# A change to a kernel

A Trainium2 kernel in Tile. Each change is traced through the code before it is run; then its result is given, and at the end why.

## The inputs

The reference program's inputs, by name, type and shape:

~~~text
L0_attn_x: float32 [32, 256, 128]
L0_attn_Wq: float32 [128, 128]
L0_attn_bq: float32 [128]
L0_attn_Wk: float32 [128, 128]
L0_attn_bk: float32 [128]
L0_attn_Wv: float32 [128, 128]
L0_attn_bv: float32 [128]
L0_attn_Wo: float32 [128, 128]
L0_attn_bo: float32 [128]
L0_ffn_w1_w: float32 [512, 128]
L0_ffn_w1_s: float32 [512]
L0_ffn_w2_w: float32 [512, 128]
L0_ffn_w2_s: float32 [512]
L0_ffn_h1_w: float32 [512, 512]
L0_ffn_h1_s: float32 [512]
L0_ffn_h2_w: float32 [512, 512]
L0_ffn_h2_s: float32 [512]
L0_ffn_w3_w: float32 [128, 512]
L0_ffn_w3_s: float32 [128]
~~~

## The kernel

This version passes the check below.

~~~python
from contextlib import ExitStack
import concourse.bass as bass
import concourse.tile as tile
from concourse import mybir
from concourse.masks import make_identity
from concourse._compat import with_exitstack
F32 = mybir.dt.float32
F32R = mybir.dt.float32r
BF16 = mybir.dt.bfloat16
I32 = mybir.dt.int32
AF = mybir.ActivationFunctionType
ALU = mybir.AluOpType
AX = mybir.AxisListType
PSUM = bass.MemoryType.PSUM
P = 128
B, T, D = 32, 256, 128
H, HD = 16, 8
W = 8
PAIRING, ROWS1, ROWS2 = 2, 62, 64
G, C = 4, 4
LEAD = 3
VHEAD = HD + 1
VSLOT = 3 * VHEAD
VCOLS = H // 2 * VSLOT + 32 + VHEAD - VSLOT
HID = 512
KC = HID // P
NPAIR = B // 2
TOK = 2 * T
NT = TOK // P
BIG = -(2.0**100)
EPS = 1e-5
class InOrder:
    def __init__(self, tc, engine):
        self.tc, self.engine = tc, engine
    def __getattr__(self, name):
        call = getattr(self.engine, name)
        return lambda *args, **kw: self.tc.keep_in_program_order(call(*args, **kw))
@with_exitstack
def tile_attn_ffn(
    ctx: ExitStack,
    tc: tile.TileContext,
    x: bass.AP,
    wqT: bass.AP,
    wkT: bass.AP,
    wvT: bass.AP,
    woT: bass.AP,
    bq: bass.AP,
    bk: bass.AP,
    bv: bass.AP,
    bo: bass.AP,
    w1T: bass.AP,
    w2T: bass.AP,
    h1T: bass.AP,
    h2T: bass.AP,
    w3T: bass.AP,
    s1: bass.AP,
    s2: bass.AP,
    sh1: bass.AP,
    sh2: bass.AP,
    s3: bass.AP,
    out: bass.AP,
):
    nc = tc.nc
    pe, vec, act, sp = (InOrder(tc, e) for e in (nc.tensor, nc.vector, nc.scalar, nc.sync))
    const = ctx.enter_context(tc.tile_pool(name="const", bufs=1))
    xv = x.rearrange("(n t p) d -> n p t d", t=NT, p=P)
    ov = out.rearrange("(n t p) d -> n p t d", t=NT, p=P)
    enter = ctx.enter_context
    xin = [const.tile([P, NT, D], F32, name=f"x{i}") for i in range(4)]
    x1s = [const.tile([P, NT, D], F32, name=f"x1_{i}") for i in range(3)]
    stats = enter(tc.tile_pool(name="stats", bufs=3))
    xtp = enter(tc.tile_pool(name="xtp", bufs=1))
    hlp = enter(tc.tile_pool(name="hlp", bufs=1))
    mp = enter(tc.tile_pool(name="mp", bufs=2))
    def load_x(n):
        t = xin[n % 4]
        sp.dma_start(out=t, in_=xv[n])
        return t
    xs = {0: load_x(0)}
    qs = [const.tile([P, W, TOK], F32R, name=f"qs{i}") for i in range(2)]
    ks = [const.tile([P, W, TOK], F32R, name=f"ks{i}") for i in range(2)]
    vec.memset(qs[0].bitcast(F32), 0.0)
    ident = const.tile([P, P], F32, name="ident")
    make_identity(nc, ident)
    half = const.tile([P, NT], F32, name="half")
    nc.gpsimd.memset(half, -0.5)
    nc.gpsimd.memset(ks[0].bitcast(F32), 0.0)
    ident_b = const.tile([P, P], BF16, name="ident_b")
    nothing = const.tile([P, 1], F32, name="nothing")
    wq_sb = const.tile([P, D], F32, name="wq_sb")
    wk_sb = const.tile([P, D], F32, name="wk_sb")
    bq_sb = const.tile([P, 1], F32, name="bq_sb")
    bk_sb = const.tile([P, 1], F32, name="bk_sb")
    wv_sb = const.tile([P, D], F32, name="wv_sb")
    bv_sb = const.tile([P, D], F32, name="bv_sb")
    wo_sb = const.tile([P, D], F32, name="wo_sb")
    bo_sb = const.tile([P, D], F32, name="bo_sb")
    tri_q = const.tile([P, P], BF16, name="tri_q")
    sctx = ctx.enter_context(ExitStack())
    setup = sctx.enter_context(tc.tile_pool(name="setup", bufs=1))
    raws = []
    for src, w_bias, bias, nm, eng in (
        (wqT, bq_sb, bq, "q", act), (wkT, bk_sb, bk, "k", sp),
    ):
        raw = setup.tile([P, D], F32, name=f"raw{nm}")
        eng.dma_start(out=raw, in_=src)
        raws.append(raw)
        for p in range(2):
            eng.dma_start(
                out=w_bias[64 * p : 64 * p + 64, :],
                in_=bias.rearrange("(f p) d e -> p d e f", p=2)[p],
            )
    def prepare(func):
        act.activation(nothing, half[:, 0:1], func)
    prepare(AF.Identity)
    act.dma_start(out=wv_sb, in_=wvT)
    act.dma_start(out=bv_sb, in_=bv.to_broadcast([P, D]))
    act.dma_start(out=bo_sb, in_=bo.to_broadcast([P, D]))
    for a in range(G):
        act.dma_start(
            out=wo_sb[C * HD * a : C * HD * (a + 1), :],
            in_=woT[:, :, a, :].rearrange("c d o -> (c d) o"),
        )
    for raw, dst in zip(raws, (wq_sb, wk_sb)):
        vec.tensor_copy(
            dst.rearrange("i (p d g) -> i p d g", p=2, g=W),
            raw.rearrange("i (g p d) -> i p d g", p=2, g=W),
        )
    vec.tensor_scalar(wq_sb, wq_sb, HD**-0.5, None, ALU.mult)
    vec.tensor_scalar(bq_sb, bq_sb, HD**-0.5, None, ALU.mult)
    def constants(step, one, value, lo, hi, nm):
        t = setup.tile([4, TOK], F32, name=nm)
        nc.gpsimd.iota(
            t, pattern=[[0, 2], [step, T]], base=0, channel_multiplier=0,
            allow_small_or_imprecise_dtypes=True,
        )
        nc.gpsimd.affine_select(
            out=t, in_=t, pattern=[[0, TOK]], base=1, channel_multiplier=-1,
            compare_op=ALU.is_ge, fill=0.0,
        )
        nc.gpsimd.affine_select(
            out=t, in_=t, pattern=[[0, TOK]], base=-one, channel_multiplier=1,
            compare_op=ALU.not_equal, fill=1.0,
        )
        u = setup.tile([4, TOK], F32, name=nm + "_mask")
        nc.gpsimd.memset(u, value)
        nc.gpsimd.affine_select(
            out=u, in_=u, pattern=[[0, 2], [1, T]], base=2 * P - lo, channel_multiplier=-P,
            compare_op=ALU.is_ge, fill=0.0,
        )
        nc.gpsimd.affine_select(
            out=u, in_=u, pattern=[[0, 2], [-1, T]], base=hi - 2 * P, channel_multiplier=P,
            compare_op=ALU.is_ge, fill=0.0,
        )
        nc.gpsimd.tensor_tensor(t, t, u, ALU.add)
        return t
    ones = setup.tile([2, TOK], F32, name="ones")
    nc.gpsimd.memset(ones, 1.0)
    const_rows = {
        "q": constants(-1, 0, 1.0, 0, 63, "qconst"),
        "k": constants(1, 1, BIG, 64, 127, "kconst"),
    }
    def stack_rows(dst, r, rows, eng):
        for p in range(2):
            eng.dma_start(
                out=dst.bitcast(F32)[64 * p + r : 64 * p + r + 2, :, :],
                in_=rows.unsqueeze(1).to_broadcast([2, W, TOK]),
            )
    def stack_constants(dst, nm, eng):
        for e in range(2):
            stack_rows(dst, W * e, const_rows[nm][2 * e : 2 * e + 2, :], eng)
    make_identity(nc, ident_b)
    nc.gpsimd.memset(tri_q, 0.0)
    nc.gpsimd.affine_select(
        out=tri_q, in_=tri_q, pattern=[[-1, P]], base=0, channel_multiplier=1,
        compare_op=ALU.is_ge, fill=BIG,
    )
    vaug = []
    for i in range(2):
        t = const.tile([P, NT, VCOLS], F32, name=f"vaug{i}")
        nc.gpsimd.memset(t, 0.0)
        for e in range(2):
            at = 2 * e * VHEAD + HD
            nc.gpsimd.memset(t[:, :, at : H // 2 * VSLOT : VSLOT], 1.0)
        vaug.append(t)
    layers = (
        ("w1", w1T, 1, HID), ("w2", w2T, 1, HID), ("h1", h1T, KC, HID), ("h2", h2T, KC, HID),
        ("w3", w3T, KC, D),
    )
    near = {
        nm: const.tile([P, k, o], F32R, name=f"{nm}_near") for nm, _, k, o in layers
    }
    sc = {}
    for nm in ("s1", "s2", "sh1", "sh2"):
        sc[nm] = const.tile([P, KC], F32, name=nm)
    sc["s3"] = const.tile([P, 1], F32, name="s3")
    def load_layers(pool):
        got = {}
        for nm, src, k, o in layers:
            got[nm] = pool.tile([P, k, o], F32, name=f"{nm}_sb")
            sp.dma_start(out=got[nm], in_=src.rearrange("(k p) o -> p k o", p=P))
        return got
    def load_scales():
        for dst, src in (
            (sc["s1"], s1), (sc["s2"], s2), (sc["sh1"], sh1), (sc["sh2"], sh2),
            (sc["s3"], s3.rearrange("o d -> d o")),
        ):
            sp.dma_start(out=dst, in_=src)
    def layernorm(y, dst, nm):
        st = stats.tile([P, NT, 6], F32, name=f"st{nm}", tag="st")
        mv = stats.tile([P, NT, 2], F32, name=f"mv{nm}", tag="mv")
        rs = stats.tile([P, NT], F32, name=f"rs{nm}", tag="rs")
        for t in range(NT):
            vec.bn_stats(st[:, t, :], y[:, t, :])
        for t in range(NT):
            vec.bn_aggr(mv[:, t, :], st[:, t, :])
        vec.tensor_scalar(rs, mv[:, :, 1], EPS, None, ALU.add)
        nc.gpsimd.tensor_tensor(rs, rs, half, ALU.pow)
        yield
        for t in range(NT):
            vec.tensor_scalar(
                dst[:, t, :], y[:, t, :], mv[:, t, 0:1], rs[:, t : t + 1], ALU.subtract, ALU.mult
            )
    ps_s = enter(tc.tile_pool(name="ps_s", bufs=3, space=PSUM))
    ps_w = enter(tc.tile_pool(name="ps_w", bufs=2, space=PSUM))
    def work(nm):
        return ps_w.tile([P, 512], F32, name=nm, tag="work")
    def two(nm):
        return ps_s.tile([P, 2, 512], F32, name=nm, tag="s")
    pairs = {}
    def halves(n, ps, bias, nm):
        pool = setup if n == 1 else hlp
        hi = pool.tile([P, TOK], F32R, name=f"{nm}hi_{n}", tag=f"{nm}hi")
        act.activation(hi, ps, AF.Identity, bias=bias)
        lo = pool.tile([P, TOK], F32R, name=f"{nm}lo_{n}", tag=f"{nm}lo")
        vec.scalar_tensor_tensor(
            lo, ps, bias, hi.bitcast(F32), ALU.add, ALU.subtract
        )
        return hi, lo
    def stack(n, nm, eng=sp):
        for r, part in {
            "q": ((0, 0), (1, 0), (2, 1), (3, 1)), "k": ((0, 0), (2, 0), (1, 1), (3, 1))
        }[nm]:
            eng.dma_start(
                out=pairs[n][nm][PAIRING + r :: W, :, :].bitcast(F32),
                in_=pairs[n][nm + "s"][part].bitcast(F32),
            )
    def project(n):
        xn = xs[n]
        if n + 1 < NPAIR:
            xs[n + 1] = load_x(n + 1)
        pt = work(f"pxT_{n}")
        for t in range(NT):
            pe.transpose(pt[:, t * P : (t + 1) * P], xn[:, t, :], ident)
        xT = xtp.tile([P, TOK], F32, name=f"xT_{n}", tag="xT", bufs=2)
        vec.tensor_copy(xT, pt)
        for t in range(NT):
            nc.gpsimd.tensor_tensor(xn[:, t, :], xn[:, t, :], bo_sb, ALU.add)
        yield
        pq = work(f"pq_{n}")
        pe.matmul(pq, lhsT=wq_sb, rhs=xT, start=True, stop=True)
        q = halves(n, pq, bq_sb, "q")
        yield
        pk = work(f"pk_{n}")
        pe.matmul(pk, lhsT=wk_sb, rhs=xT, start=True, stop=True)
        k = halves(n, pk, bk_sb, "k")
        m = mp.tile([P, 2, 2, H], F32, name=f"m_{n}", tag="m")
        pairs[n] = dict(
            q=qs[n % 2], k=ks[n % 2], qs=q, ks=k, m=m, xT=xT, xb=xs.pop(n)
        )
    def project_values(n):
        xT, v = pairs[n]["xT"], vaug[n % 2]
        pairs[n]["v"] = v
        pv = work(f"pv_{n}")
        for t in range(NT):
            pe.matmul(
                pv[:, t * D : (t + 1) * D], lhsT=xT[:, t * P : (t + 1) * P], rhs=wv_sb,
                start=True, stop=True,
            )
        to = v[:, :, 0 : H // 2 * VSLOT].rearrange("p t (r c k) -> p t r c k", r=2, c=C)
        src = pv.rearrange("p (t r e c d) -> p t r e c d", t=NT, r=2, e=2, c=C)
        bias = bv_sb.rearrange("p (r e c d) -> p r e c d", r=2, e=2, c=C)
        for r in range(2):
            for e in range(2):
                vec.tensor_tensor(
                    to[:, :, r, :, 2 * e * VHEAD : 2 * e * VHEAD + HD], src[:, :, r, e],
                    bias[:, r, e].unsqueeze(1).to_broadcast([P, NT, C, HD]), ALU.add,
                )
    def mask(s, p, first, count):
        rows = slice(64 * p, 64 * p + 64)
        for f in range(2):
            pe.matmul(
                s[64 * f : 64 * f + 64, :, first + 64 * f : first + 64 * f + 64],
                lhsT=ident_b[rows, rows],
                rhs=tri_q[rows, rows].unsqueeze(1).to_broadcast([64, count, 64]),
                start=False, stop=True, tile_position=(64 * p, 64 * f),
            )
    def row_maxima(n, i):
        q, k, m = (pairs[n][w] for w in "qkm")
        mv = m.rearrange("i b c (p g) -> i p g b c", p=2)
        a, part = divmod(i, 3)
        if part < 2:
            g = 2 * a + part
            s = two(f"s1_{n}_{g}").rearrange("i p (b j) -> i p b j", b=2)
            for b in range(2):
                for p in range(2):
                    rows = slice(64 * p, 64 * p + ROWS1)
                    pe.matmul(
                        s[:, p, b, :], lhsT=q[rows, g, b * T + P : (b + 1) * T],
                        rhs=k[rows, g, b * T : (b + 1) * T], start=(b == 0), stop=False,
                    )
            for p in range(2):
                mask(s[:, p], p, P, 2)
            vec.tensor_reduce(mv[:, :, g, :, 1], s, AX.X, ALU.max, negate=True)
            return
        s = two(f"s1_{n}_{a}d").rearrange("i p (h b j) -> i p h b j", h=2, b=2)
        for h in range(2):
            for b in range(2):
                for p in range(2):
                    rows = slice(64 * p, 64 * p + ROWS1)
                    i0 = b * T
                    pe.matmul(
                        s[:, p, h, b, :], lhsT=q[rows, 2 * a + h, i0 : i0 + P],
                        rhs=k[rows, 2 * a + h, i0 : i0 + P],
                        start=(h == 0 and b == 0), stop=False,
                    )
        for p in range(2):
            mask(s[:, p].rearrange("i h b j -> i (h b) j"), p, 0, 4)
        vec.tensor_reduce(
            mv[:, :, 2 * a : 2 * a + 2, :, 0], s, AX.X, ALU.max, negate=True
        )
    def maxima_to_rows(n):
        q, m = pairs[n]["q"], pairs[n]["m"]
        pm = work(f"pm_{n}")
        for t in range(NT):
            pe.transpose(pm[0:H, t * P : (t + 1) * P], m[:, t // 2, t % 2, :], ident)
        hi = mp.tile([H, TOK], F32R, name=f"mhi_{n}", tag="mhi", bufs=1)
        act.copy(hi, pm[0:H, :])
        lo = mp.tile([H, TOK], F32R, name=f"mlo_{n}", tag="mlo", bufs=1)
        vec.tensor_tensor(lo, pm[0:H, :], hi.bitcast(F32), ALU.subtract)
        for p in range(2):
            for r, part in enumerate((hi, lo)):
                at = 64 * p + ROWS1 + r
                sp.dma_start(
                    out=q[at : at + 1, :, :].bitcast(F32),
                    in_=part[W * p : W * (p + 1), :].bitcast(F32),
                )
    def weigh(n, i):
        q, k = (pairs[n][w] for w in "qk")
        a, part = divmod(i, 3)
        es = pairs[n].setdefault(("e", a), [])
        if part < 2:
            g = 2 * a + part
            s = two(f"s2_{n}_{g}").rearrange("j p (b i) -> j p b i", b=2)
            for b in range(2):
                for p in range(2):
                    rows = slice(64 * p, 64 * p + ROWS2)
                    pe.matmul(
                        s[:, p, b, :], lhsT=k[rows, g, b * T : b * T + P],
                        rhs=q[rows, g, b * T : (b + 1) * T], start=(b == 0), stop=(b == 1),
                    )
            e = ep.tile([P, 2, 2, T], F32, name=f"e_{n}_{g}", tag="e")
            on_diagonal = e[:, :, :, 0:P].rearrange("j p b i -> j (p b) i")
        else:
            s = two(f"s2_{n}_{a}d").rearrange("j p (h b i) -> j p h b i", h=2, b=2)
            for h in range(2):
                for b in range(2):
                    for p in range(2):
                        rows = slice(64 * p, 64 * p + ROWS2)
                        j0 = b * T + P
                        pe.matmul(
                            s[:, p, h, b, :], lhsT=k[rows, 2 * a + h, j0 : j0 + P],
                            rhs=q[rows, 2 * a + h, j0 : j0 + P],
                            start=(h == 0 and b == 0), stop=(h == 1 and b == 1),
                        )
            e = ep.tile([P, 2, 2, 2, P], F32, name=f"e_{n}_{a}d", tag="e")
            on_diagonal = e.rearrange("j p h b i -> j (p h b) i")
        act.activation(e, s, AF.Exp)
        nc.gpsimd.affine_select(
            out=on_diagonal, in_=on_diagonal, pattern=[[0, on_diagonal.shape[1]], [1, P]],
            base=0, channel_multiplier=-1, compare_op=ALU.is_ge, fill=0.0,
        )
        es.append(e)
    def outputs(n, a):
        v = pairs[n]["v"]
        *first, second = pairs[n][("e", a)]
        r, e = divmod(a, 2)
        if e == 0:
            pairs[n]["pa"] = work(f"pa_{n}_{r}").rearrange("c (b i) -> c b i", b=2)
        pa = pairs[n]["pa"]
        for jc in range(2):
            for b in range(2):
                for c in range(C):
                    h, p = c // 2, c % 2
                    at = VSLOT * (C * r + c) + VHEAD * e
                    pe.matmul(
                        pa[32 * c : 32 * (c + 1), b, jc * P :],
                        lhsT=v[:, 2 * b + jc, at : at + 32],
                        rhs=second[:, p, h, b, :] if jc else first[h][:, p, b, :],
                        start=(e == b == jc == 0), stop=(e == b == jc == 1),
                        tile_position=(0, 32 * c),
                    )
            if jc == 0:
                yield
        if e == 0:
            return
        oT = op.tile([P, TOK], F32, name=f"oT_{n}_{r}", tag="oT", bufs=1)
        act.copy(oT, pa.rearrange("c b i -> c (b i)"))
        yield
        if r == 0:
            pairs[n]["on"] = op.tile([P, NT, D], F32, name=f"on_{n}", tag="on", bufs=1)
        on = pairs[n]["on"].rearrange("i t (r e c d) -> i t r e c d", r=2, e=2, c=C)
        po = work(f"pt_{n}_{r}").rearrange("i (t c k) -> i t c k", t=NT, c=C)
        for t in range(NT):
            pe.transpose(po[:, t].rearrange("i c k -> i (c k)"), oT[:, t * P : (t + 1) * P], ident)
        rec = mp.tile([P, NT, C, 2], F32, name=f"rec_{n}_{r}", tag="rec")
        vec.reciprocal(rec, po[:, :, :, HD : HD + VHEAD + 1 : VHEAD])
        for e in range(2):
            vec.tensor_tensor(
                on[:, :, r, e], po[:, :, :, VHEAD * e : VHEAD * e + HD],
                rec[:, :, :, e : e + 1].to_broadcast([P, NT, C, HD]), ALU.mult,
            )
    def finish(n):
        on = pairs[n]["on"]
        pt = work(f"pon_{n}")
        for t in range(NT):
            pe.transpose(pt[:, t * P : (t + 1) * P], on[:, t, :], ident)
        onT = op.tile([P, TOK], F32, name=f"onT_{n}", tag="onT", bufs=1)
        vec.tensor_copy(onT, pt)
        yield
        po = work(f"po_{n}")
        for t in range(NT):
            pe.matmul(
                po[:, t * D : (t + 1) * D], lhsT=onT[:, t * P : (t + 1) * P], rhs=wo_sb,
                start=True, stop=True,
            )
        y = pairs[n]["xb"]
        vec.tensor_tensor(y, po.rearrange("p (t d) -> p t d", d=D), y, ALU.add)
    def first_norm(n):
        x1 = x1s[n % 3]
        yield from layernorm(pairs[n]["xb"], x1, f"a_{n}")
        pairs[n] = dict(x1=x1)
    def turn(n, exact):
        pt = work(f"px1T_{n}")
        for t in range(NT):
            pe.transpose(pt[:, t * P : (t + 1) * P], pairs[n]["x1"][:, t, :], ident)
        x1T = xtp.tile([P, 2, TOK], F32R, name=f"x1T_{n}", tag="x1T")
        if exact:
            act.copy(x1T[:, 0, :], pt)
            vec.tensor_tensor(x1T[:, 1, :], pt, x1T[:, 0, :].bitcast(F32), ALU.subtract)
        else:
            x1T = x1T.bitcast(F32)
            vec.tensor_copy(x1T[:, 0, :], pt)
        pairs[n]["x1T"] = x1T
    def product(ps, w, parts, start, stop):
        for i, part in enumerate(parts):
            pe.matmul(
                ps, lhsT=w, rhs=part, start=start and i == 0,
                stop=stop and i == len(parts) - 1,
            )
    def feed(n, exact, ws, hp, gp):
        final = n == NPAIR - 1
        even, odd = ("odd", "even") if final else ("even", "odd")
        x1T = pairs[n]["x1T"]
        parts = range(2 if exact else 1)
        kind = F32R if exact else F32
        h = hp.tile([P, len(parts), KC, TOK], kind, name=f"h0_{n}", tag=even)
        for o in range(KC):
            cols = slice(o * P, (o + 1) * P)
            pab = two(f"pw_{n}_{o}")
            pa, pb = pab[:, 0, :], pab[:, 1, :]
            product(pa, ws["w1"][:, 0, cols], [x1T[:, i, :] for i in parts], True, True)
            product(pb, ws["w2"][:, 0, cols], [x1T[:, i, :] for i in parts], True, True)
            sg = gp.tile([P, TOK], F32, name=f"sg_{n}_{o}", tag="sg")
            act.activation(sg, pa, AF.Silu, scale=sc["s1"][:, o : o + 1])
            whole = gp.tile([P, TOK], F32, name=f"h0w_{n}_{o}", tag="whole") if exact else h[:, 0, o, :]
            vec.scalar_tensor_tensor(
                whole, pb, sc["s2"][:, o : o + 1], sg, ALU.mult, ALU.mult
            )
            if exact:
                vec.tensor_copy(h[:, 0, o, :], whole)
                (nc.gpsimd if o < (1 if final else 2) else vec).tensor_tensor(
                    h[:, 1, o, :], whole, h[:, 0, o, :].bitcast(F32), ALU.subtract
                )
            yield
        prepare(AF.Gelu)
        for w, s, nm, tag in (
            (ws["h1"], sc["sh1"], "odd", odd), (ws["h2"], sc["sh2"], "even", even)
        ):
            got = hp.tile([P, len(parts), KC, TOK], kind, name=f"h{nm}_{n}", tag=tag)
            for os in ((0, 1), (2,), (3,)):
                both = two(f"p{nm}_{n}_{os[0]}")
                ph = {o: both[:, o - os[0], :] for o in os}
                for ks in ((0, 1, 2), (3,)):
                    for o in os:
                        for k in ks:
                            product(
                                ph[o], w[:, k, o * P : (o + 1) * P],
                                [h[:, i, k, :] for i in parts], k == 0, k == KC - 1,
                            )
                for o in os:
                    yield
                    if not exact:
                        act.activation(got[:, 0, o, :], ph[o], AF.Gelu, scale=s[:, o : o + 1])
                        continue
                    whole = gp.tile([P, TOK], F32, name=f"{nm}w_{n}_{o}", tag="whole")
                    hi, lo = (got[:, i, o, :] for i in range(2))
                    hasty = nm == "even" and o == KC - 1
                    if not hasty:
                        act.activation(hi, ph[o], AF.Gelu, scale=s[:, o : o + 1])
                    act.activation(whole, ph[o], AF.Gelu, scale=s[:, o : o + 1])
                    if hasty:
                        vec.tensor_copy(hi, whole)
                    vec.tensor_tensor(lo, whole, hi.bitcast(F32), ALU.subtract)
            h = got
        if n < NPAIR - 2:
            prepare(AF.Exp)
        elif not final:
            prepare(AF.Silu)
        pairs[n]["h"] = h
    def inexact_weights():
        found = const.tile([P, 11], F32, name="found")
        at = 0
        for nm, *_ in layers:
            rows = [t[nm].rearrange("p k o -> p (k o)") for t in (loaded, near)]
            for c in range(0, rows[0].shape[1], HID):
                whole, part = (t[:, c : c + HID] for t in rows)
                act.copy(part, whole)
                differ = once.tile([P, HID], F32, name=f"differ_{at}", tag="differ")
                vec.scalar_tensor_tensor(
                    differ, whole, 1.0, part.bitcast(F32), ALU.mult, ALU.not_equal,
                    accum_out=found[:, at : at + 1],
                )
                at += 1
                yield
        ones_col = const.tile([P, 1], F32, name="ones_col")
        nc.gpsimd.memset(ones_col, 1.0)
        count = work("pcount")
        pe.matmul(count[0:1, 0:11], lhsT=ones_col, rhs=found, start=True, stop=True)
        total = const.tile([1, 1], F32, name="total")
        vec.tensor_reduce(total, count[0:1, 0:11], AX.X, ALU.add)
        number = const.tile([1, 1], I32, name="number")
        vec.tensor_copy(number, total)
        pairs["inexact"] = number
    def last(n, exact, ws, gp):
        h = pairs[n]["h"]
        pT = work(f"pw3_{n}")
        for k in range(KC):
            parts = [h[:, i, k, :] for i in range(2 if exact else 1)]
            product(pT, ws["w3"][:, k, :], parts, k == 0, k == KC - 1)
        yT = gp.tile([P, TOK], F32, name=f"yT_{n}", tag="sg")
        act.activation(yT, pT, AF.Copy, scale=sc["s3"])
        yield
        po = work(f"py_{n}").rearrange("p (t d) -> p t d", d=D)
        for t in range(NT):
            pe.transpose(po[:, t, :], yT[:, t * P : (t + 1) * P], ident)
        y = yp.tile([P, NT, D], F32, name=f"y2_{n}", tag="y")
        vec.tensor_tensor(y, po, pairs[n]["x1"], ALU.add)
        z = yp.tile([P, NT, D], F32, name=f"z_{n}", tag="z")
        yield
        yield from layernorm(y, z, f"f_{n}")
        sp.dma_start(out=ov[n], in_=z)
        del pairs[n]
    def run(gen):
        for _ in gen:
            pass
    for n in range(2):
        run(project(n))
        if n:
            vec.memset(qs[n].bitcast(F32), 0.0)
            nc.gpsimd.memset(ks[n].bitcast(F32), 0.0)
        for nm, dst, eng in (("q", qs[n], sp), ("k", ks[n], act)):
            stack(n, nm, eng)
            stack_constants(dst, nm, eng)
        project_values(n)
        stack_rows(ks[n], ROWS1, ones, act)
    sctx.close()
    ep = enter(tc.tile_pool(name="ep", bufs=5))
    op = enter(tc.tile_pool(name="op", bufs=2))
    yp = enter(tc.tile_pool(name="yp", bufs=2))
    lctx = ctx.enter_context(ExitStack())
    once = lctx.enter_context(tc.tile_pool(name="once", bufs=1))
    for i in range(3 * G):
        row_maxima(0, i)
    maxima_to_rows(0)
    loaded = load_layers(once)
    load_scales()
    for i in range(LEAD):
        row_maxima(1, i)
    def step(n, exact=None, ws=None, hp=None, gp=None):
        side = iter(())
        settling = (
            last(n - 2, exact, ws, gp) if n > 1 else first_norm(0) if n else inexact_weights()
        )
        ahead = project(n + 2) if n + 2 < NPAIR else iter(())
        for i in range(3 * G):
            weigh(n, i)
            j = i if n else i + LEAD
            if n + 1 < NPAIR and j < 3 * G:
                row_maxima(n + 1, j)
            next(side, None)
            if n and i == 9:
                turn(n - 1, exact)
            if i in (0, 2, 4, 6) if n else i:
                next(settling, None)
            if i in ((3, 4, 5) if n == 1 else (1, 3, 5)):
                next(ahead, None)
            if i % 3 == 2:
                run(side)
                side = outputs(n, i // 3)
        run(settling)
        run(ahead)
        if n + 2 < NPAIR:
            stack(n + 2, "q")
            stack(n + 2, "k")
        def rest():
            yield from side
            yield
            if n + 1 < NPAIR:
                maxima_to_rows(n + 1)
                yield
            last_steps = finish(n)
            next(last_steps)
            yield
            if n + 2 < NPAIR:
                project_values(n + 2)
                yield
            yield from last_steps
            if n:
                yield
                yield from first_norm(n)
            if n == NPAIR - 1:
                yield
                turn(n, exact)
        if n:
            prepare(AF.Silu)
        due = rest()
        for _ in feed(n - 1, exact, ws, hp, gp) if n else ():
            next(due, None)
        run(due)
    def others(exact, ws, hp, gp):
        for n in range(1, NPAIR):
            step(n, exact, ws, hp, gp)
        settling = last(NPAIR - 2, exact, ws, gp)
        for i, _ in enumerate(feed(NPAIR - 1, exact, ws, hp, gp)):
            if i in (3, 4, 8, 9):
                next(settling, None)
        run(last(NPAIR - 1, exact, ws, gp))
    step(0)
    inexact = nc.values_load(
        pairs.pop("inexact"), min_val=0, max_val=P * HID * 11,
        skip_runtime_bounds_check_because="it is only compared with zero",
    )
    lctx.close()
    kept = dict(xs), {n: dict(pair) for n, pair in pairs.items()}
    with tc.If(inexact == 0) as branch:
        with tc.tile_pool(name="hp", bufs=1) as hp, tc.tile_pool(name="gp", bufs=2) as gp:
            others(True, near, hp, gp)
    xs.update(kept[0])
    pairs.update(kept[1])
    with branch.Else():
        with (
            tc.tile_pool(name="ws", bufs=1) as wp, tc.tile_pool(name="hp", bufs=1) as hp,
            tc.tile_pool(name="gp", bufs=1) as gp,
        ):
            others(False, load_layers(wp), hp, gp)
def kernel(**inputs):
    import numpy as np
    import concourse.bacc as bacc
    from concourse.bass_utils import run_bass_kernel_spmd as run
    a = {k.split("_", 1)[1]: np.asarray(v) for k, v in inputs.items()}
    def heads(w):
        w = w.reshape(G, C, HD, *w.shape[1:])
        return w.transpose(1, 2, 0, *range(3, w.ndim))
    def scale(s):
        return s.reshape(KC, P).T
    ins = {
        "x": a["attn_x"].reshape(B * T, D),
        "wqT": a["attn_Wq"].T,
        "wkT": a["attn_Wk"].T,
        "wvT": a["attn_Wv"].T,
        "woT": heads(a["attn_Wo"].T),
        "bq": heads(a["attn_bq"]),
        "bk": heads(a["attn_bk"]),
        "bv": a["attn_bv"].reshape(1, D),
        "bo": a["attn_bo"].reshape(1, D),
        "w1T": a["ffn_w1_w"].T,
        "w2T": a["ffn_w2_w"].T,
        "h1T": a["ffn_h1_w"].T,
        "h2T": a["ffn_h2_w"].T,
        "w3T": a["ffn_w3_w"].T,
        "s1": scale(a["ffn_w1_s"]),
        "s2": scale(a["ffn_w2_s"]),
        "sh1": scale(a["ffn_h1_s"]),
        "sh2": scale(a["ffn_h2_s"]),
        "s3": a["ffn_w3_s"].reshape(1, D),
    }
    nc = bacc.Bacc("TRN2", target_bir_lowering=False, num_devices=1)
    arrays, args = {}, []
    for name, v in ins.items():
        v = np.ascontiguousarray(v)
        arrays[f"in_{name}_dram"] = v
        args.append(
            nc.dram_tensor(
                f"in_{name}_dram", v.shape, mybir.dt.from_np(v.dtype), kind="ExternalInput"
            ).ap()
        )
    args.append(nc.dram_tensor("out_dram", (B * T, D), F32, kind="ExternalOutput").ap())
    with tile.TileContext(nc) as tc:
        tile_attn_ffn(tc, *args)
    r = run(nc, [arrays], core_ids=[0])
    return r.results[0]["out_dram"].reshape(B, T, D)
~~~

## The check

Each version is built for the chip and then run in the instruction-level simulator with its race detector on. The run must end, and the outputs must be finite and agree with the reference within bounds. A version can fail by a data race, a semaphore race, a deadlock, NaN or inf, wrong values, a read of memory that it has not written, or a refusal by the build. The simulator fills memory that was never written with NaN and refuses most reads of bytes that still belong to an earlier tile. Tile gives a tile its slot at its first write; tiles of one tag take their slots in the order in which the code first writes them, while other ready work may be reordered; a deadlock over slots is found when the kernel is built.

## Change 1, to the kernel above

~~~diff
--- before.py
+++ after.py
@@ -18,7 +18,7 @@
 W = 8
 PAIRING, ROWS1, ROWS2 = 2, 62, 64
 G, C = 4, 4
-LEAD = 3
+LEAD, LAG = 2, 3
 VHEAD = HD + 1
 VSLOT = 3 * VHEAD
 VCOLS = H // 2 * VSLOT + 32 + VHEAD - VSLOT
@@ -79,12 +79,23 @@
     xs = {0: load_x(0)}
     qs = [const.tile([P, W, TOK], F32R, name=f"qs{i}") for i in range(2)]
     ks = [const.tile([P, W, TOK], F32R, name=f"ks{i}") for i in range(2)]
-    vec.memset(qs[0].bitcast(F32), 0.0)
+    sctx = ctx.enter_context(ExitStack())
+    setup = sctx.enter_context(tc.tile_pool(name="setup", bufs=1))
+    row = setup.tile([P, 1], F32, name="row")
+    for p in range(2):
+        nc.gpsimd.iota(
+            row[64 * p : 64 * p + 64, :], pattern=[[0, 1]], base=0, channel_multiplier=1,
+            allow_small_or_imprecise_dtypes=True,
+        )
+    half = const.tile([P, NT], F32, name="half")
+    nc.gpsimd.memset(half, -0.5)
+    number = setup.tile([P, TOK], F32, name="number_of")
+    nc.gpsimd.iota(
+        number, pattern=[[0, 2], [1, T]], base=0, channel_multiplier=0,
+        allow_small_or_imprecise_dtypes=True,
+    )
     ident = const.tile([P, P], F32, name="ident")
     make_identity(nc, ident)
-    half = const.tile([P, NT], F32, name="half")
-    nc.gpsimd.memset(half, -0.5)
-    nc.gpsimd.memset(ks[0].bitcast(F32), 0.0)
     ident_b = const.tile([P, P], BF16, name="ident_b")
     nothing = const.tile([P, 1], F32, name="nothing")
     wq_sb = const.tile([P, D], F32, name="wq_sb")
@@ -96,8 +107,6 @@
     wo_sb = const.tile([P, D], F32, name="wo_sb")
     bo_sb = const.tile([P, D], F32, name="bo_sb")
     tri_q = const.tile([P, P], BF16, name="tri_q")
-    sctx = ctx.enter_context(ExitStack())
-    setup = sctx.enter_context(tc.tile_pool(name="setup", bufs=1))
     raws = []
     for src, w_bias, bias, nm, eng in (
         (wqT, bq_sb, bq, "q", act), (wkT, bk_sb, bk, "k", sp),
@@ -114,61 +123,46 @@
         act.activation(nothing, half[:, 0:1], func)
     prepare(AF.Identity)
     act.dma_start(out=wv_sb, in_=wvT)
+    for raw, dst, scale in zip(raws, (wq_sb, wk_sb), (HD**-0.5, 1.0)):
+        act.activation(
+            dst.rearrange("i (p d g) -> i p d g", p=2, g=W),
+            raw.rearrange("i (g p d) -> i p d g", p=2, g=W), AF.Copy, scale=scale,
+        )
+    act.activation(bq_sb, bq_sb, AF.Copy, scale=HD**-0.5)
     act.dma_start(out=bv_sb, in_=bv.to_broadcast([P, D]))
-    act.dma_start(out=bo_sb, in_=bo.to_broadcast([P, D]))
-    for a in range(G):
-        act.dma_start(
-            out=wo_sb[C * HD * a : C * HD * (a + 1), :],
-            in_=woT[:, :, a, :].rearrange("c d o -> (c d) o"),
-        )
-    for raw, dst in zip(raws, (wq_sb, wk_sb)):
-        vec.tensor_copy(
-            dst.rearrange("i (p d g) -> i p d g", p=2, g=W),
-            raw.rearrange("i (g p d) -> i p d g", p=2, g=W),
-        )
-    vec.tensor_scalar(wq_sb, wq_sb, HD**-0.5, None, ALU.mult)
-    vec.tensor_scalar(bq_sb, bq_sb, HD**-0.5, None, ALU.mult)
-    def constants(step, one, value, lo, hi, nm):
-        t = setup.tile([4, TOK], F32, name=nm)
-        nc.gpsimd.iota(
-            t, pattern=[[0, 2], [step, T]], base=0, channel_multiplier=0,
-            allow_small_or_imprecise_dtypes=True,
-        )
-        nc.gpsimd.affine_select(
-            out=t, in_=t, pattern=[[0, TOK]], base=1, channel_multiplier=-1,
-            compare_op=ALU.is_ge, fill=0.0,
-        )
-        nc.gpsimd.affine_select(
-            out=t, in_=t, pattern=[[0, TOK]], base=-one, channel_multiplier=1,
-            compare_op=ALU.not_equal, fill=1.0,
-        )
-        u = setup.tile([4, TOK], F32, name=nm + "_mask")
-        nc.gpsimd.memset(u, value)
-        nc.gpsimd.affine_select(
-            out=u, in_=u, pattern=[[0, 2], [1, T]], base=2 * P - lo, channel_multiplier=-P,
-            compare_op=ALU.is_ge, fill=0.0,
-        )
-        nc.gpsimd.affine_select(
-            out=u, in_=u, pattern=[[0, 2], [-1, T]], base=hi - 2 * P, channel_multiplier=P,
-            compare_op=ALU.is_ge, fill=0.0,
-        )
-        nc.gpsimd.tensor_tensor(t, t, u, ALU.add)
-        return t
-    ones = setup.tile([2, TOK], F32, name="ones")
-    nc.gpsimd.memset(ones, 1.0)
-    const_rows = {
-        "q": constants(-1, 0, 1.0, 0, 63, "qconst"),
-        "k": constants(1, 1, BIG, 64, 127, "kconst"),
-    }
-    def stack_rows(dst, r, rows, eng):
-        for p in range(2):
-            eng.dma_start(
-                out=dst.bitcast(F32)[64 * p + r : 64 * p + r + 2, :, :],
-                in_=rows.unsqueeze(1).to_broadcast([2, W, TOK]),
-            )
-    def stack_constants(dst, nm, eng):
-        for e in range(2):
-            stack_rows(dst, W * e, const_rows[nm][2 * e : 2 * e + 2, :], eng)
+    fills = {}
+    def constants(nm, col):
+        t = setup.tile([P, TOK], F32, name=f"{nm}const")
+        vec.tensor_scalar(t, number, col["lo"], col["value"], ALU.is_ge, ALU.mult)
+        vec.scalar_tensor_tensor(t, number, col["hi"], t, ALU.is_le, ALU.mult)
+        vec.scalar_tensor_tensor(t, number, col["slope"], t, ALU.mult, ALU.add)
+        fills[nm] = t, col["base"]
+    def fill(dst, nm, eng, groups=slice(0, W)):
+        t, base = fills[nm]
+        to = dst[:, groups, :]
+        t = t.unsqueeze(1).to_broadcast([P, groups.stop - groups.start, TOK])
+        if eng is act:
+            act.activation(to, t, AF.Identity, bias=base)
+        else:
+            eng.tensor_scalar(to, t, base, None, ALU.add)
+    def column(nm):
+        return setup.tile([P, 1], F32, name=f"col_{nm}")
+    q, k = (
+        {w: column(f"{nm}_{w}") for w in ("lo", "hi", "value", "slope", "base")} for nm in "qk"
+    )
+    vec.tensor_scalar(q["base"], row, 0.0, None, ALU.is_equal)
+    vec.tensor_scalar(q["slope"], row, 1.0, -1.0, ALU.is_equal, ALU.mult)
+    vec.tensor_scalar(q["value"], row, float(W), None, ALU.is_equal)
+    for col, at in ((k, 64), (q, 0)):
+        for w, first in (("lo", at), ("hi", at + 63)):
+            vec.tensor_scalar(col[w], row, float(P), float(first - W * P), ALU.mult, ALU.add)
+    vec.scalar_tensor_tensor(q["value"], row, float(W + 1), q["value"], ALU.is_equal, ALU.add)
+    vec.tensor_scalar(k["base"], row, float(ROWS1), None, ALU.is_ge)
+    vec.tensor_scalar(k["value"], q["value"], BIG, None, ALU.mult)
+    vec.tensor_tensor(k["base"], k["base"], q["slope"], ALU.subtract)
+    k["slope"] = q["base"]
+    constants("k", k)
+    fill(ks[0], "k", act)
     make_identity(nc, ident_b)
     nc.gpsimd.memset(tri_q, 0.0)
     nc.gpsimd.affine_select(
@@ -297,7 +291,7 @@
             )
     def row_maxima(n, i):
         q, k, m = (pairs[n][w] for w in "qkm")
-        mv = m.rearrange("i b c (p g) -> i p g b c", p=2)
+        mv = m.rearrange("i b c (e p g) -> i e p g b c", e=2, p=2)[:, i // 6]
         a, part = divmod(i, 3)
         if part < 2:
             g = 2 * a + part
@@ -311,7 +305,7 @@
                     )
             for p in range(2):
                 mask(s[:, p], p, P, 2)
-            vec.tensor_reduce(mv[:, :, g, :, 1], s, AX.X, ALU.max, negate=True)
+            vec.tensor_reduce(mv[:, :, g % C, :, 1], s, AX.X, ALU.max, negate=True)
             return
         s = two(f"s1_{n}_{a}d").rearrange("i p (h b j) -> i p h b j", h=2, b=2)
         for h in range(2):
@@ -327,23 +321,28 @@
         for p in range(2):
             mask(s[:, p].rearrange("i h b j -> i (h b) j"), p, 0, 4)
         vec.tensor_reduce(
-            mv[:, :, 2 * a : 2 * a + 2, :, 0], s, AX.X, ALU.max, negate=True
-        )
-    def maxima_to_rows(n):
+            mv[:, :, 2 * a % C : 2 * a % C + 2, :, 0], s, AX.X, ALU.max, negate=True
+        )
+    def maxima_to_rows(n, halves=(0, 1)):
         q, m = pairs[n]["q"], pairs[n]["m"]
-        pm = work(f"pm_{n}")
-        for t in range(NT):
-            pe.transpose(pm[0:H, t * P : (t + 1) * P], m[:, t // 2, t % 2, :], ident)
-        hi = mp.tile([H, TOK], F32R, name=f"mhi_{n}", tag="mhi", bufs=1)
-        act.copy(hi, pm[0:H, :])
-        lo = mp.tile([H, TOK], F32R, name=f"mlo_{n}", tag="mlo", bufs=1)
-        vec.tensor_tensor(lo, pm[0:H, :], hi.bitcast(F32), ALU.subtract)
-        for p in range(2):
+        pm = work(f"pm_{n}_{halves[0]}")
+        e0, rows = halves[0], W * len(halves)
+        for t in range(NT):
+            pe.transpose(
+                pm[0:rows, t * P : (t + 1) * P],
+                m[:, t // 2, t % 2, W * e0 : W * e0 + rows], ident,
+            )
+        hi = mp.tile([H, TOK], F32R, name=f"mhi_{n}_{e0}", tag="mhi", bufs=1)
+        act.copy(hi[0:rows, :], pm[0:rows, :])
+        lo = mp.tile([H, TOK], F32R, name=f"mlo_{n}_{e0}", tag="mlo", bufs=1)
+        vec.tensor_tensor(
+            lo[0:rows, :], pm[0:rows, :], hi[0:rows, :].bitcast(F32), ALU.subtract
+        )
+        for i, e in enumerate(halves):
             for r, part in enumerate((hi, lo)):
-                at = 64 * p + ROWS1 + r
                 sp.dma_start(
-                    out=q[at : at + 1, :, :].bitcast(F32),
-                    in_=part[W * p : W * (p + 1), :].bitcast(F32),
+                    out=q[ROWS1 + r :: 64, C * e : C * e + C, :].bitcast(F32),
+                    in_=part[W * i : W * i + W, :].bitcast(F32),
                 )
     def weigh(n, i):
         q, k = (pairs[n][w] for w in "qk")
@@ -564,26 +563,41 @@
     def run(gen):
         for _ in gen:
             pass
-    for n in range(2):
-        run(project(n))
-        if n:
-            vec.memset(qs[n].bitcast(F32), 0.0)
-            nc.gpsimd.memset(ks[n].bitcast(F32), 0.0)
-        for nm, dst, eng in (("q", qs[n], sp), ("k", ks[n], act)):
-            stack(n, nm, eng)
-            stack_constants(dst, nm, eng)
-        project_values(n)
-        stack_rows(ks[n], ROWS1, ones, act)
+    ahead = project(0)
+    next(ahead)
+    constants("q", q)
+    fill(qs[0], "q", vec)
+    run(ahead)
+    stack(0, "q", sp)
+    stack(0, "k", act)
+    fill(ks[1], "k", nc.gpsimd)
+    ahead = project(1)
+    next(ahead)
+    fill(qs[1], "q", vec)
+    run(ahead)
+    stack(1, "q", sp)
+    stack(1, "k", act)
+    project_values(0)
+    act.dma_start(out=bo_sb, in_=bo.to_broadcast([P, D]))
+    for a in range(G):
+        act.dma_start(
+            out=wo_sb[C * HD * a : C * HD * (a + 1), :],
+            in_=woT[:, :, a, :].rearrange("c d o -> (c d) o"),
+        )
     sctx.close()
     ep = enter(tc.tile_pool(name="ep", bufs=5))
     op = enter(tc.tile_pool(name="op", bufs=2))
     yp = enter(tc.tile_pool(name="yp", bufs=2))
     lctx = ctx.enter_context(ExitStack())
     once = lctx.enter_context(tc.tile_pool(name="once", bufs=1))
-    for i in range(3 * G):
+    for i in range(6):
         row_maxima(0, i)
-    maxima_to_rows(0)
+    project_values(1)
+    maxima_to_rows(0, (0,))
     loaded = load_layers(once)
+    for i in range(6, 3 * G):
+        row_maxima(0, i)
+    maxima_to_rows(0, (1,))
     load_scales()
     for i in range(LEAD):
         row_maxima(1, i)
@@ -595,28 +609,34 @@
         ahead = project(n + 2) if n + 2 < NPAIR else iter(())
         for i in range(3 * G):
             weigh(n, i)
-            j = i if n else i + LEAD
-            if n + 1 < NPAIR and j < 3 * G:
+            j = i + {0: LEAD, 1: -LAG}.get(n, 0)
+            if n + 1 < NPAIR and 0 <= j < 3 * G:
                 row_maxima(n + 1, j)
             next(side, None)
             if n and i == 9:
                 turn(n - 1, exact)
-            if i in (0, 2, 4, 6) if n else i:
+            if i in (0, 2, 4, 6) if n else i < 11:
                 next(settling, None)
             if i in ((3, 4, 5) if n == 1 else (1, 3, 5)):
                 next(ahead, None)
             if i % 3 == 2:
                 run(side)
                 side = outputs(n, i // 3)
+            if n == 0 and i == 3 * G - LEAD:
+                maxima_to_rows(1)
         run(settling)
         run(ahead)
         if n + 2 < NPAIR:
             stack(n + 2, "q")
-            stack(n + 2, "k")
+            stack(n + 2, "k", sp if n else act)
         def rest():
             yield from side
             yield
-            if n + 1 < NPAIR:
+            if n == 1:
+                for i in range(3 * G - LAG, 3 * G):
+                    row_maxima(2, i)
+                    yield
+            if 0 < n < NPAIR - 1:
                 maxima_to_rows(n + 1)
                 yield
             last_steps = finish(n)
~~~

### Trace

1. Hunks, in order.
- `LEAD, LAG = 2, 3` replaces `LEAD = 3`.
- The `qs[0]`/`ks[0]` memsets go. The `setup` pool opens earlier, with new tiles `row` [P,1] and `number` [P,512]; `half` moves up.
- Weight permutation and scaling go from VectorE to ScalarE `Copy` activations. The DMAs of `bo_sb` and `wo_sb` leave this place.
- `constants`, `ones`, `stack_rows` and `stack_constants` are replaced by column tiles, a new `constants`, and `fill`, which writes all of `qs`/`ks`.
- `row_maxima` lays out `m` as (e p g). `maxima_to_rows` takes `halves` and writes `q[ROWS1 + r :: 64, C*e : C*e+C, :]`.
- The preamble is unrolled: `project(0)`, fills, stacks, `project(1)`, `project_values(0)`, and only then the DMAs of `bo_sb` and `wo_sb`. Maxima of pair 0 are done in halves.
- `step` changes its index offsets, its `maxima_to_rows` placement, and `rest` for n == 1.

2. Are the new constant rows the same as the old ones? Old q: partition 0 is 1, partition 1 is -i, 8 is 1 for i in 0..63, 9 is 1 for i in 128..191. New q: `base` = (row == 0), `slope` = -(row == 1), `value` = (row == 8) + (row == 9). `lo` = 128*row + 0 - 1024 gives 0 at row 8 and 128 at row 9; `hi` gives 63 and 191. These match. For k: `lo` gives 64 and 192, `hi` 127 and 255, `value` is BIG at rows 8 and 9, `slope` is (row == 0), so row 0 holds i. `base` = (row >= 62) - q slope gives 1 at rows 62 and 63 and 1 at row 1. This matches the old k rows plus the old `ones`. Rows 64..127 repeat, because `row` restarts at 0 on the upper half. All values (up to 255, 1, a power of two) have few significant bits, so a rounding F32R write should keep them.

3. Are the operands of `fill` legal? `to` is [128,8,512] in SBUF, the input a broadcast of [128,512], the scalar a [P,1] fp32 column. ScalarE takes a pointer bias, VectorE a pointer scalar, and GpSimd touches only SBUF. `eng is act` compares the same wrapper object. The column originally made for `k["slope"]` is never written, and also never read, since `k["slope"] = q["base"]` replaces it.

4. Does the fill overwrite stacked rows? `fill(qs[0], "q", vec)` precedes `stack(0, "q", sp)`; `fill(ks[0], "k", act)` precedes `stack(0, "k", act)`. For pair 1, `fill(ks[1], ...)` and `fill(qs[1], ...)` both come before the two stacks. Tile tracks these overlapping writes in code order. The stacked partitions are 2..5 modulo 8, highest 61 in each half, so rows 62 and 63 keep the fill.

5. Weights: `wq_sb` receives the permuted raw values times HD**-0.5 in one instruction, `wk_sb` times 1.0, and `bq_sb` is scaled in place. Each is written before `pe.matmul(pq, lhsT=wq_sb, ...)`. Sound.

6. The DMAs that moved: who reads `bo_sb` and `wo_sb`, and when? `wo_sb` is read in `finish`, first reached in `step(0)`'s `rest`, after the preamble. That one is fine. `bo_sb` is read inside `project`, which the diff leaves alone:
`nc.gpsimd.tensor_tensor(xn[:, t, :], xn[:, t, :], bo_sb, ALU.add)`.
It sits before the first `yield`. Run the new preamble: `ahead = project(0)`; `next(ahead)` runs to that first yield. It issues `load_x(1)`, four transposes, the copy to `xT`, and four GpSimd additions t = 0..3, each reading all [128,128] of `bo_sb`.

7. Has anything written `bo_sb` by then? Its only definition is `const.tile([P, D], F32, name="bo_sb")`, with no initial value. Its only writer is `act.dma_start(out=bo_sb, in_=bo.to_broadcast([P, D]))`. In the old text that stood right after the `bv_sb` DMA, ahead of `run(project(0))`. The new text has it after `project_values(0)`, so after `next(ahead)` of both `project(0)` and `project(1)`. Eight additions read it earlier in program order.

8. Could scheduling move the DMA ahead of those reads? The dependencies follow the order in which instructions are traced: the additions come first, so the later DMA is a write after a read and has to wait for them. Priority reordering cannot turn it into their producer. The bytes of `bo_sb` have no writer before the first addition, on any schedule. The tile has not even had its first write when it is read. So `xin[0]` would take unwritten data, NaN in the simulator, later added in `finish` through `y = pairs[n]["xb"]`.

9. Remaining places: the maxima layout. For i = 0..5, i // 6 is 0 and g runs 0..3, giving columns 4p + g; for i = 6..11 they are 8 + 4p + g % 4. In `maxima_to_rows(0, (1,))`, e0 = 1 transposes columns 8..15 into rows 0..7; the DMA sends them to partitions 62 + r and 126 + r, groups 4..7. With both halves, i = 1 uses part rows 8..15. The ordering (p, g) agrees on both sides.

10. The `step` schedule. n = 0: rows 0 and 1 of pair 1 come ahead, then j = 2 at i = 0 up to j = 11 at i = 9; `maxima_to_rows(1)` comes at i = 12 - 2 = 10. n = 1: j = i - 3 covers 0..8, and `rest` covers 9..11 before `maxima_to_rows(2)`. n = 2: j = i, all twelve, then `maxima_to_rows(3)` in `rest`. At n = 15 there is no next pair, and 0 < n < 15 is false. `settling` advances for i = 0..10, eleven times as before. `project_values(1)` precedes `outputs(1, ...)`. Nothing is lost here.

11. Space: the removed `ones`, constant and mask tiles took more per partition than `number`, two constant tiles and the small columns. Growth is not a concern.

12. Weighing: the sole fault found is the GpSimd read of `bo_sb` in `project(0)` and `project(1)` before its only DMA, certain on every schedule. NaN in the output would be its consequence, but the read of unwritten memory is met first. A refusal at build, because a tile without a slot is read, is a lesser possibility. The forecast is a read of never-written memory.

Verdict before the run: it reads memory that it has not written, or goes out of bounds (chance of passing: 3 in 100).

### Result

The version read memory that it had not written, or went out of bounds.

~~~text
RuntimeError: Attempt to read data for sbuf tensor bo_sb_106 (id: 30) accessed memory that's uninitialized
~~~

## Trying a fix

Steps 6 to 8 found this fault: `bo_sb_106` is the `bo_sb` that the additions in `project(0)` and `project(1)` read before its only DMA. A repair can write it before the first `next(ahead)`; beside the `bv_sb` DMA serves both, and `wo_sb` can stay late.

~~~diff
--- before.py
+++ after.py
@@ -131,4 +131,5 @@
     act.activation(bq_sb, bq_sb, AF.Copy, scale=HD**-0.5)
     act.dma_start(out=bv_sb, in_=bv.to_broadcast([P, D]))
+    act.dma_start(out=bo_sb, in_=bo.to_broadcast([P, D]))
     fills = {}
     def constants(nm, col):
@@ -579,5 +580,4 @@
     stack(1, "k", act)
     project_values(0)
-    act.dma_start(out=bo_sb, in_=bo.to_broadcast([P, D]))
     for a in range(G):
         act.dma_start(
~~~

The DMA now precedes all eight early additions in code order, so Tile makes each wait for it, and the later pairs read the same constant. No tile or space is added. The `wo_sb` DMAs still precede `finish(0)`. The remaining risk is a second fault hidden behind the early stop, in the fills, the halved maxima or the values; the trace's checks of those hold, so a pass is likely. Chance of passing: 88 in 100.

The patched version passed the check.

The pass confirms that the early `bo_sb` DMA cures the fault and that no second one lay behind it in the check; the patched version was not run on a chip. Both hunks ran together, so the removal of the late DMA is not proven alone. Given up is the deferral of the `bo_sb` load, while that of `wo_sb` stays. A place just before `ahead = project(0)` would also serve.

## Why change 1 failed

The rule that decides the case is that the bytes of `bo_sb` that these GpSimd additions read need a write earlier in program order than their first read; that a version can fail by a read of memory that it has not written comes from the check's text, and the order comes from the code. Before the change, the DMA stood in the setup lines ahead of `run(project(n))`. A chip would be harmed too (not run): the additions would put whatever SBUF held into the residual of pairs 0 and 1.

The trace in hindsight. Steps 6 to 8 decided it: they matched the unchanged read before the first `yield` in `project` against the moved DMA. NT is 4, so two projections give the eight additions of step 7. The result settles the doubt in step 12: the build did not refuse the tile, and the simulator stopped at a read. NaN in the output, the consequence that step 12 named, was not reached. The patched version keeps the new constants, the split maxima and the new `step` indices, so its pass supports steps 2 to 5, 9 and 10 in the simulator.

To carry over. When a constant's load is moved later in a preamble, list every reader of it, including those inside generators that the diff leaves untouched, and find which `next` or `run` first reaches each one.
